# A change to a kernel

A Trainium2 kernel in Tile for eight cores. Each change is traced through the code before it is run; then its result is given, and at the end why.

## The inputs

From the reference program:

~~~python
kernel_name = 'mk_seq_preln_d1_jaxref_r4_71c0b6'
~~~

The reference program's inputs, by name, type and shape, before any split over the cores:

~~~text
L0_attn_X: bfloat16 [8, 512, 256]
L0_attn_Wq: bfloat16 [256, 1024]
L0_attn_Wk: bfloat16 [256, 256]
L0_attn_Wv: bfloat16 [256, 256]
L0_attn_Wo: bfloat16 [1024, 256]
L0_ffn_ln1_g: bfloat16 [256]
L0_ffn_ln1_b: bfloat16 [256]
L0_ffn_w1: bfloat16 [1024, 256]
L0_ffn_b1: bfloat16 [1024]
L0_ffn_ln2_g: bfloat16 [1024]
L0_ffn_ln2_b: bfloat16 [1024]
L0_ffn_w2: bfloat16 [256, 1024]
L0_ffn_b2: bfloat16 [256]
~~~

## The kernel

This version passes the check below.

~~~python
from contextlib import ExitStack
import ml_dtypes
import numpy as np
import concourse.bass as bass
from concourse import mybir
from concourse.libnrt import PhysicalAddress, get_dma_mask_from_physical, logical_to_physical_core_id
BF = mybir.dt.bfloat16
F32 = mybir.dt.float32
ALU = mybir.AluOpType
ACT = mybir.ActivationFunctionType
AX = mybir.AxisListType
ET = mybir.EngineType
NT = 7
QW = 55
KW = 122
EPS = 1e-5
BIG = 1e30
def input_shard_spec():
    return {"L0_attn_X": (("core_a", "core_b", "hbm"), None, None)}
def bcast(ap, dims):
    return bass.AP(tensor=ap.tensor, offset=ap.offset, ap=[ap.ap[0]] + dims)
def kernel(tc, ins, outs):
    nc = tc.nc
    x = ins["L0_attn_X"]
    out = outs[0]
    q = np.arange(64)[:, None]
    k = np.arange(128)[None, :]
    ok0 = k <= q
    ok1 = (k <= q + 64) & ((k < 4) | (k >= q + 1))
    j = k - 4
    ok2 = (j < 0) | ((q <= j) & (j <= q + 63))
    ml = np.stack([np.where(o, 0.0, -BIG) for o in (ok0, ok1, ok2)], 1)
    ml = np.concatenate([ml, ml], 0).astype(ml_dtypes.bfloat16)
    qq = np.arange(512)[:, None]
    kk_ = np.arange(512)[None, :]
    mf = np.where((kk_ <= qq) & ((kk_ < 4) | (kk_ >= qq - 63)), 0.0, -3e38).astype(ml_dtypes.bfloat16)
    ident_d = nc.inline_tensor(np.eye(128).astype(ml_dtypes.bfloat16), name="ident_c")
    ml_d = nc.inline_tensor(ml.reshape(128, 384), name="maskl_c")
    mf_d = nc.inline_tensor(mf, name="maskf_c")
    with (
        tc.sbuf_pool(name="const", bufs=1) as cp,
        tc.sbuf_pool(name="work", bufs=2) as wp,
        tc.psum_pool(name="psum", bufs=1) as pp,
        ExitStack() as es,
    ):
        xt = cp.tile([128, 4, 256], BF, name="xt")
        xv = x[0].rearrange("(i p) d -> p i d", p=128)
        nc.sync.dma_start(out=xt[:, 0:2, :], in_=xv[:, 0:2, :])
        nc.scalar.dma_start(out=xt[:, 2:4, :], in_=xv[:, 2:4, :])
        ident = cp.tile([128, 128], BF, name="ident")
        nc.scalar.dma_start(out=ident[:], in_=ident_d[:, :])
        wk = cp.tile([128, 2, 256], BF, name="wk")
        wv = cp.tile([128, 2, 256], BF, name="wv")
        wq = cp.tile([128, 2, 1024], BF, name="wq")
        nc.scalar.dma_start(out=wk[:], in_=ins["L0_attn_Wk"].rearrange("(k p) n -> p k n", p=128))
        wqv = ins["L0_attn_Wq"].rearrange("(k p) (cc half c d) -> k cc half p c d", p=128, cc=2, half=2, c=4)
        wqd = wq[:].rearrange("p k (cc c half d) -> k cc half p c d", cc=2, half=2, c=4)
        for cc in range(2):
            for half in range(2):
                for kk in range(2):
                    nc.sync.dma_start(out=wqd[kk, cc, half], in_=wqv[kk, cc, half])
        nc.scalar.dma_start(out=wv[:], in_=ins["L0_attn_Wv"].rearrange("(k p) n -> p k n", p=128))
        maskl = cp.tile([128, 3, 128], BF, name="maskl")
        nc.sync.dma_start(out=maskl[:].rearrange("p a b -> p (a b)"), in_=ml_d[:, :])
        pid = nc.gpsimd.partition_id()
        own = cp.tile([128, 512], BF, name="own")
        og = cp.tile([128, 2], BF, name="og")
        nc.gpsimd.dma_start(out=own[:, 0:256], in_=ins["L0_ffn_w1"][bass.ds(pid * 128, 128), :])
        vecs = cp.tile([32, 128], BF, name="vecs")
        nc.vector.memset(vecs[:], 0.0)
        for name, r0, n in (
            ("ln1_g", 0, 2),
            ("ln1_b", 2, 2),
            ("b1", 4, 8),
            ("ln2_g", 12, 8),
            ("ln2_b", 20, 8),
        ):
            nc.sync.dma_start(
                out=vecs[r0 : r0 + n, :],
                in_=ins["L0_ffn_" + name].rearrange("(n p) -> n p", p=128),
            )
        b2row = cp.tile([1, 256], BF, name="b2row")
        nc.sync.dma_start(out=b2row[:], in_=ins["L0_ffn_b2"].rearrange("(o n) -> o n", o=1))
        wo = cp.tile([128, 8, 256], BF, name="wo")
        wov = ins["L0_attn_Wo"].rearrange("(cc half c d) n -> cc half d c n", cc=2, half=2, c=4, d=64)
        for cc in range(2):
            for half in range(2):
                nc.sync.dma_start(
                    out=wo[half * 64 : half * 64 + 64, cc * 4 : cc * 4 + 4, :], in_=wov[cc, half]
                )
        maskf = cp.tile([128, 4, 512], BF, name="maskf")
        nc.sync.dma_start(out=maskf[:], in_=mf_d.rearrange("(i p) n -> p i n", p=128))
        ones = cp.tile([128, 128], BF, name="ones")
        nc.vector.memset(ones[:], 1.0)
        ones32 = cp.tile([128, 128], F32, name="ones32")
        nc.vector.memset(ones32[:], 1.0)
        mhalf = cp.tile([128, 2], F32, name="mhalf")
        nc.vector.memset(mhalf[:], -0.5)
        xT = cp.tile([128, 2, 520], BF, name="xT")
        qT = cp.tile([128, 8, 520], BF, name="qT")
        kp = cp.tile([128, 2, 520], BF, name="kp")
        vn = cp.tile([128, 4, 4, 65], BF, name="vn")
        v = cp.tile([128, 8, 4, 65], BF, name="v")
        rall = cp.tile([128, 9, 2, 4], F32, name="rall")
        w2g = cp.tile([128, 8, 256], BF, name="w2g")
        for t in (xT[:, :, 512:520], qT[:, :, 512:520], kp[:, :, 512:520]):
            nc.vector.memset(t, 0.0)
        for t in (vn[:, :, :, 64:65], rall[:]):
            nc.vector.memset(t, 1.0)
        def warm(n):
            wt = pp.tile([128, 512], F32, name="warm", tag="s", bufs=2)
            for i in range(n):
                nc.tensor.matmul(
                    wt[:], lhsT=ones[:], rhs=bcast(ones[:, 0:1], [[0, 4], [1, 128]]), start=True, stop=True
                )
        wall = cp.tile([128, 8, 772], BF, name="wall")
        mineW = cp.tile([128, 772], BF, name="mineW")
        aall = cp.tile([128, 8, 2], F32, name="aall")
        every = [cp.tile([128, 8, 256], BF, name="every%d" % i) for i in range(4)]
        mine = [cp.tile([128, 256], BF, name="mine%d" % i) for i in range(4)]
        cl = es.enter_context(
            tc.collective(
                replica_groups=[list(range(8))],
                shared_outs=[aall[:], wall[:]] + [e[:] for e in every],
                sems=6,
            )
        )
        st4 = cp.tile([128, 4, 6], F32, name="st4")
        mv4 = cp.tile([128, 4, 2], F32, name="mv4")
        rs4 = cp.tile([128, 4], F32, name="rs4")
        xn = cp.tile([128, 4, 256], BF, name="xn")
        def norm1_stats():
            for h in range(2):
                for i in (2 * h, 2 * h + 1):
                    nc.vector.bn_stats(out=st4[:, i, :], in_=xt[:, i, :])
                for i in (2 * h, 2 * h + 1):
                    nc.vector.bn_aggr(out=mv4[:, i, :], in_=st4[:, i, :])
                rs = rs4[:, 2 * h : 2 * h + 2]
                nc.vector.tensor_scalar(
                    out=rs, in0=mv4[:, 2 * h : 2 * h + 2, 1], scalar1=EPS, scalar2=None, op0=ALU.add
                )
                nc.gpsimd.tensor_tensor(out=rs, in0=rs, in1=mhalf[:], op=ALU.pow)
                if h == 1:
                    nc.gpsimd.dma_start(
                        out=own[:, 256:512].rearrange("p (c h) -> p c h", c=2),
                        in_=ins["L0_ffn_w2"].rearrange("(c p) h -> p c h", p=128)[:, :, bass.ds(pid * 128, 128)],
                    )
        def norm1(h):
            pT = pp.tile([128, 2, 256], BF, name="pT", tag="s", bufs=2)
            for e in range(2):
                i = 2 * h + e
                nc.vector.tensor_scalar(
                    out=xn[:, i, :],
                    in0=xt[:, i, :],
                    scalar1=mv4[:, i, 0:1],
                    scalar2=rs4[:, i : i + 1],
                    op0=ALU.subtract,
                    op1=ALU.mult,
                )
                for c in range(2):
                    nc.tensor.transpose(
                        pT[:, c, e * 128 : e * 128 + 128], xn[:, i, c * 128 : c * 128 + 128], ident[:]
                    )
            dst = xT[:, :, h * 256 : h * 256 + 256]
            if h == 0:
                nc.scalar.copy(out=dst, in_=pT[:])
            else:
                nc.vector.tensor_copy(out=dst, in_=pT[:])
        def queries(h, c):
            pq = pp.tile([128, 2, 256], F32, name="pq", tag="o" if h == 0 and c < 4 else "y", bufs=2)
            for e in range(2):
                for kk in range(2):
                    nc.tensor.matmul(
                        pq[:, e, :],
                        lhsT=wq[:, kk, (c + e) * 128 : (c + e) * 128 + 128],
                        rhs=xT[:, kk, h * 256 : h * 256 + 256],
                        start=kk == 0,
                        stop=kk == 1,
                    )
            dst = qT[:, c : c + 2, h * 256 : h * 256 + 256]
            if h == 1 or c % 4 == 0:
                nc.scalar.copy(out=dst, in_=pq[:])
            else:
                nc.vector.tensor_copy(out=dst, in_=pq[:])
        kA = cp.tile([128, 2, NT, KW], BF, name="kA")
        def keys():
            for cc in range(2):
                pk = pp.tile([128, 512], F32, name="pk", tag="s", bufs=2)
                for kk in range(2):
                    nc.tensor.matmul(
                        pk[:],
                        lhsT=wk[:, kk, cc * 128 : cc * 128 + 128],
                        rhs=xT[:, kk, 0:512],
                        start=kk == 0,
                        stop=kk == 1,
                    )
                if cc == 0:
                    nc.scalar.copy(out=kp[:, cc, 0:512], in_=pk[:])
                else:
                    nc.vector.tensor_copy(out=kp[:, cc, 0:512], in_=pk[:])
            for cc in range(2):
                nc.vector.tensor_copy(out=kA[:, cc, :, 0:4], in_=bcast(kp[:, cc, 0:4], [[0, NT], [1, 4]]))
                nc.vector.tensor_copy(
                    out=kA[:, cc, :, 4:KW], in_=bcast(kp[:, cc, 65:66], [[QW, NT], [1, 118]])
                )
        def vals(t2):
            pv = pp.tile([128, 2, 4, 64], F32, name="pv", tag="o", bufs=2)
            for e in range(2):
                t = t2 * 2 + e
                for kk in range(2):
                    nc.tensor.matmul(
                        pv[:, e, :, :],
                        lhsT=xT[:, kk, t * 128 : t * 128 + 128],
                        rhs=wv[:, kk, :],
                        start=kk == 0,
                        stop=kk == 1,
                    )
            dst = vn[:, t2 * 2 : t2 * 2 + 2, :, 0:64]
            if t2 == 0:
                nc.scalar.copy(out=dst, in_=pv[:])
            else:
                nc.vector.tensor_copy(out=dst, in_=pv[:])
        def windows():
            nc.sync.dma_start(
                out=v[0:4, 1:8].rearrange("p t a b -> p t (a b)"), in_=bcast(vn[0:4, 0], [[0, 7], [1, 260]])
            )
            for t in range(1, 8):
                a = 65 + QW * (t - 1)
                b = min(a + 118, 512)
                m = (a // 128 + 1) * 128
                for lo, hi in ((a, m), (m, b)):
                    if lo < hi:
                        r = 4 + lo - a
                        nc.sync.dma_start(
                            out=v[r : r + hi - lo, t].rearrange("p a b -> p (a b)"),
                            in_=vn[lo % 128 : lo % 128 + hi - lo, lo // 128].rearrange("p a b -> p (a b)"),
                        )
        yT = cp.tile([128, 8, 520], BF, name="yT")
        units = [(0, 0, 64, 0, 64), (0, 1, 128, 64, 64)] + [
            (t, 2, KW - t // 7, 73 + QW * t, QW) for t in range(1, 8)
        ]
        def scores(ui):
            t, mi, nk, q0, nq = units[ui]
            ps = pp.tile([128, 2, 512], F32, name="ps_s", tag="s", bufs=2)
            for half in range(2):
                hs = slice(half * 64, half * 64 + nq)
                nc.tensor.matmul(
                    ps[0:nk, half, 0 : 8 * nq],
                    lhsT=maskl[hs, mi, 0:nk],
                    rhs=bcast(ident[hs, half * 64 : half * 64 + 1], [[0, 8], [1, nq]]),
                    start=True,
                    stop=False,
                )
            for cc in range(2):
                for half in range(2):
                    hs = slice(half * 64, half * 64 + 64)
                    nc.tensor.matmul(
                        ps[0:nk, half, cc * 4 * nq : (cc + 1) * 4 * nq],
                        lhsT=kp[hs, cc, 0:nk] if t == 0 else kA[hs, cc, t - 1, 0:nk],
                        rhs=qT[hs, cc * 4 : cc * 4 + 4, q0 : q0 + nq],
                        start=False,
                        stop=cc == 1,
                    )
            p = wp.tile([128, 2, 512], BF, name="p", bufs=3)
            nc.scalar.activation(
                out=p[0:nk, :, 0 : 8 * nq], in_=ps[0:nk, :, 0 : 8 * nq], func=ACT.Exp, scale=0.125
            )
            return p
        yns = {}
        def values(ui, pm):
            t, mi, nk, q0, nq = units[ui]
            yn = wp.tile([128, 2, 2, 2, 64], BF, name="yn", bufs=4)
            yns[ui] = yn
            pos = []
            if ui >= 7:
                both = pp.tile([128, 2, 512], F32, name="po_s", tag="s", bufs=2)
            for cc in range(2):
                if ui >= 7:
                    po = both[:, cc, 0:260].rearrange("p (a b d) -> p a b d", a=2, b=2)
                else:
                    po = pp.tile([128, 2, 2, 65], F32, name="po", tag="o", bufs=2)
                pos.append(po)
                for half in range(2):
                    for hp in range(2):
                        o = cc * 4 * nq + hp * 2 * nq
                        nc.tensor.matmul(
                            po[0 : 2 * nq, hp, half, :],
                            lhsT=pm[0:nk, half, o : o + 2 * nq],
                            rhs=(v[0:nk, t] if t else vn[0:nk, 0])[:, cc * 2 + half, :],
                            start=True,
                            stop=True,
                        )
            for cc in range(2):
                nc.vector.reciprocal(
                    out=rall[0 : 2 * nq, ui, cc, :].rearrange("p (a b) -> p a b", a=2),
                    in_=pos[cc][0 : 2 * nq, :, :, 64],
                )
            for cc in range(2):
                nc.vector.tensor_tensor(
                    out=yn[0 : 2 * nq, cc].rearrange("p a b d -> p (a b) d"),
                    in0=pos[cc][0 : 2 * nq].rearrange("p a b d -> p (a b) d")[:, :, 0:64],
                    in1=bcast(rall[0 : 2 * nq, ui, cc, :], [[1, 4], [0, 64]]),
                    op=ALU.mult,
                )
        def turn(ui):
            t, mi, nk, q0, nq = units[ui]
            yn = yns[ui]
            py = pp.tile([128, 8 * 64], BF, name="py", tag="y", bufs=2)
            for cc in range(2):
                for hp in range(2):
                    o = (cc * 4 + hp * 2) * nq
                    nc.tensor.transpose(
                        py[:, o : o + 2 * nq],
                        yn[0 : 2 * nq, cc, hp].rearrange("p b d -> p (b d)"),
                        ident[0 : 2 * nq, 0 : 2 * nq],
                    )
            dst = yT[:, :, q0 : q0 + nq]
            pv = py[:, 0 : 8 * nq].rearrange("p (c q) -> p c q", q=nq)
            if ui == 8:
                nc.vector.tensor_copy(out=dst, in_=pv)
            else:
                nc.scalar.copy(out=dst, in_=pv)
        av = cp.tile([128, 2], F32, name="av")
        vc = cp.tile([128, 32], F32, name="vc")
        vcb = cp.tile([128, 32], BF, name="vcb")
        def ternary_sums():
            asum = cp.tile([128, 2], F32, name="asum")
            junk = cp.tile([128, 512], BF, name="junk")
            for i in range(2):
                fs = slice(i * 256, i * 256 + 256)
                nc.vector.scalar_tensor_tensor(
                    out=junk[:, fs],
                    in0=own[:, fs],
                    scalar=-1.0,
                    in1=own[:, fs],
                    op0=ALU.mult,
                    op1=ALU.max,
                    accum_out=asum[:, i : i + 1],
                )
            cl.remote_dma_broadcast_einops(
                aall[:], asum[:], remote_sem=cl.sems[4], repeat="R p f -> S p R f"
            )
            cl.wait_inc(cl.sems[4], 16, acquire=[aall[:]])
        def ternary_weights():
            pa = pp.tile([128, 8, 2], F32, name="pa", tag="y", bufs=2)
            nc.tensor.matmul(
                pa[:].rearrange("p r w -> p (r w)"),
                lhsT=ones32[:],
                rhs=aall[:].rearrange("p r w -> p (r w)"),
                start=True,
                stop=True,
            )
            thr = cp.tile([128, 4], F32, name="thr")
            nc.vector.tensor_reduce(
                out=av[:], in_=pa[:].rearrange("p r w -> p w r"), axis=AX.X, op=ALU.add
            )
            nc.vector.tensor_scalar(
                out=av[:], in0=av[:], scalar1=1.0 / 262144, scalar2=1e-5, op0=ALU.mult, op1=ALU.max
            )
            nc.vector.tensor_scalar(out=thr[:, 0:2], in0=av[:], scalar1=0.5, scalar2=None, op0=ALU.mult)
            nc.vector.tensor_scalar(out=thr[:, 2:4], in0=av[:], scalar1=-0.5, scalar2=None, op0=ALU.mult)
            lo = cp.tile([128, 512], BF, name="lo")
            hi = cp.tile([128, 512], BF, name="hi")
            hls.extend([lo, hi, thr])
        def ternary_split(i):
            lo, hi, thr = hls
            fs = slice(i * 256, i * 256 + 256)
            nc.gpsimd.tensor_scalar(
                out=lo[:, fs], in0=own[:, fs], scalar1=thr[:, 2 + i : 3 + i], scalar2=None, op0=ALU.is_lt
            )
        def ternary_join(i):
            lo, hi, thr = hls
            fs = slice(i * 256, i * 256 + 256)
            nc.vector.scalar_tensor_tensor(
                out=hi[:, fs], in0=own[:, fs], scalar=thr[:, i : i + 1], in1=lo[:, fs], op0=ALU.is_gt, op1=ALU.subtract
            )
        hls = []
        def ternary_turn():
            hi = hls[1]
            pw = pp.tile([128, 512], BF, name="pw", tag="y", bufs=2)
            for c in range(4):
                nc.tensor.transpose(pw[:, c * 128 : c * 128 + 128], hi[:, c * 128 : c * 128 + 128], ident[:])
            nc.scalar.copy(out=mineW[:, 0:512], in_=pw[:])
            ogf = cp.tile([128, 2], F32, name="ogf")
            nc.vector.tensor_scalar(out=ogf[:], in0=og[:], scalar1=av[:, 1:2], scalar2=None, op0=ALU.mult)
            nc.vector.tensor_copy(out=og2[:], in_=ogf[:])
            nc.vector.tensor_scalar(
                out=mineW[:, 512:768], in0=mineW[:, 256:512], scalar1=ogf[:, 0:1], scalar2=None, op0=ALU.mult
            )
        og2 = cp.tile([128, 2], BF, name="og2")
        def ternary_send():
            pcol = pp.tile([128, 2, 2], F32, name="pcol", tag="y", bufs=2)
            for c in range(2):
                nc.tensor.matmul(
                    pcol[:, c, :],
                    lhsT=mineW[:, 256 + c * 128 : 384 + c * 128],
                    rhs=og2[:],
                    start=True,
                    stop=True,
                )
            nc.vector.tensor_copy(out=mineW[:, 768:772], in_=pcol[:].rearrange("p c k -> p (c k)"))
            cl.remote_dma_broadcast_einops(
                wall[:], mineW[:], remote_sem=cl.sems[5], repeat="R p f -> S p R f"
            )
            cl.wait_inc(cl.sems[5], 16, acquire=[wall[:]])
        bfull = cp.tile([128, 256], F32, name="bfull")
        gs = cp.tile([128, 256], F32, name="gs")
        def vectors():
            pvec = pp.tile([128, 32], BF, name="pvec", tag="y", bufs=2)
            nc.tensor.transpose(pvec[:], vecs[:], ident[0:32, 0:32])
            nc.vector.tensor_copy(out=vc[:], in_=pvec[:])
            nc.vector.tensor_copy(out=vcb[:], in_=vc[:])
        cs = cp.tile([128, 4], BF, name="cs")
        def row_sums():
            csf = cp.tile([128, 4], F32, name="csf")
            nc.vector.tensor_reduce(
                out=csf[:], in_=wall[:, :, 768:772].rearrange("p r k -> p k r"), axis=AX.X, op=ALU.add
            )
            nc.vector.tensor_copy(out=cs[:], in_=csf[:])
        def rows():
            pgb = pp.tile([128, 2, 256], F32, name="pgb", tag="y", bufs=2)
            for w in range(2):
                for c in range(2):
                    cols = slice(c * 128, c * 128 + 128)
                    nc.tensor.matmul(
                        pgb[:, w, cols],
                        lhsT=bcast(cs[:, c * 2 + w : c * 2 + w + 1], [[0, 128]]),
                        rhs=ident[:],
                        start=True,
                        stop=w == 0,
                    )
                    if w:
                        nc.tensor.matmul(
                            pgb[:, w, cols], lhsT=ones[0:1, :], rhs=b2row[:, cols], start=False, stop=True
                        )
            nc.scalar.activation(out=gs[:], in_=pgb[:, 0, :], func=ACT.Copy, scale=1.0 / 1024)
            nc.scalar.copy(out=bfull[:], in_=pgb[:, 1, :])
        def center(eng, jjs):
            for jj in jjs:
                eng.tensor_tensor(
                    out=w2g[:, jj, :], in0=wall[:, jj, 512:768], in1=gs[:], op=ALU.subtract
                )
        yT4 = yT[:, :, 0:512].rearrange("p c (i q) -> p c i q", q=128)
        x2 = cp.tile([128, 4, 256], F32, name="x2")
        zz = cp.tile([128, 4, 256], BF, name="zz")
        hT = cp.tile([128, 2, 512], BF, name="hT")
        uT = cp.tile([128, 8, 4, 129], BF, name="uT")
        nc.vector.memset(uT[:, :, :, 128:129], 1.0)
        pos = {}
        mvs = {}
        mv2 = cp.tile([128, 2], F32, name="mv2")
        rs2 = cp.tile([128, 1], F32, name="rs2")
        def project(i, cs=range(8)):
            if 0 in cs:
                pos[0] = pp.tile([128, 256], F32, name="pw_o", tag="y", bufs=2)
                nc.tensor.matmul(pos[0][:], lhsT=ident[:], rhs=xt[:, i, :], start=True, stop=False)
            for c in cs:
                nc.tensor.matmul(pos[0][:], lhsT=yT4[:, c, i, :], rhs=wo[:, c, :], start=False, stop=c == 7)
        def stats(i):
            po = pos[0]
            st = wp.tile([128, 6], F32, name="st", bufs=4)
            if i == 2:
                mv, rs = mv2, rs2
            else:
                mv = wp.tile([128, 2], F32, name="mv", bufs=4)
                rs = wp.tile([128, 1], F32, name="rs", bufs=4)
            nc.vector.bn_stats(out=st[:], in_=po[:])
            nc.vector.bn_aggr(out=mv[:], in_=st[:])
            nc.vector.tensor_scalar(
                out=rs[:], in0=mv[:, 1:2], scalar1=1.0 + EPS, scalar2=EPS * EPS, op0=ALU.mult, op1=ALU.add
            )
            nc.gpsimd.tensor_tensor(out=rs[:], in0=rs[:], in1=mhalf[:, 0:1], op=ALU.pow)
            mvs[0] = (mv, rs)
        def keep(i, eng):
            if eng is nc.scalar:
                eng.copy(out=x2[:, i, :], in_=pos[0][:])
            else:
                eng.tensor_copy(out=x2[:, i, :], in_=pos[0][:])
        def standard(i, src):
            mv, rs = (mv2, rs2) if i == 2 else mvs[0]
            nc.vector.tensor_scalar(
                out=zz[:, i, :], in0=src, scalar1=mv[:, 0:1], scalar2=rs[:], op0=ALU.subtract, op1=ALU.mult
            )
        def addb(i):
            nc.gpsimd.tensor_tensor(out=x2[:, i, :], in0=x2[:, i, :], in1=bfull[:], op=ALU.add)
        def turn_hidden(tiles):
            n = len(tiles) * 128
            ts = slice(tiles[0] * 128, tiles[0] * 128 + n)
            pz = pp.tile([128, 2, 256], BF, name="pz", tag="o" if n > 128 else "y", bufs=2)
            for c in range(2):
                for e, i in enumerate(tiles):
                    nc.tensor.transpose(
                        pz[:, c, e * 128 : e * 128 + 128], zz[:, i, c * 128 : c * 128 + 128], ident[:]
                    )
            for c in range(2):
                nc.vector.tensor_scalar(
                    out=hT[:, c, ts],
                    in0=pz[:, c, 0:n],
                    scalar1=vc[:, c : c + 1],
                    scalar2=vc[:, 2 + c : 3 + c],
                    op0=ALU.mult,
                    op1=ALU.add,
                )
        def gelu_table():
            nc.scalar.activation(out=junk1[:], in_=ones32[0:1, 0:1], func=ACT.Gelu)
        junk1 = cp.tile([1, 1], F32, name="junk1")
        def hidden(tiles, jjs=range(8)):
            n = len(tiles) * 128
            ts = slice(tiles[0] * 128, tiles[0] * 128 + n)
            for jj in jjs:
                pu = pp.tile([128, 256], F32, name="pu", tag="so"[jj % 2] if n > 128 else "oyo"[jj % 3] if tiles[0] == 3 else "o", bufs=2)
                for c in range(2):
                    nc.tensor.matmul(
                        pu[:, 0:n],
                        lhsT=wall[:, jj, c * 128 : c * 128 + 128],
                        rhs=hT[:, c, ts],
                        start=c == 0,
                        stop=c == 1,
                    )
                nc.scalar.activation(
                    out=uT[:, jj, tiles[0] : tiles[0] + len(tiles), 0:128],
                    in_=pu[:, 0:n].rearrange("p (e q) -> p e q", q=128),
                    func=ACT.Gelu,
                    scale=av[:, 0:1],
                    bias=vc[:, 4 + jj : 5 + jj],
                )
        def guard():
            ok = cp.tile([128, 72], F32, name="ok")
            cnt = cp.tile([128, 1], F32, name="cnt")
            rf = rall[:].rearrange("p a b c -> p (a b c)")
            nc.vector.tensor_scalar(out=ok[:], in0=rf, scalar1=1e-30, scalar2=None, op0=ALU.is_gt)
            nc.vector.scalar_tensor_tensor(
                out=ok[:], in0=rf, scalar=1e30, in1=ok[:], op0=ALU.is_lt, op1=ALU.mult, accum_out=cnt[:]
            )
            return cnt
        def verdict(cnt):
            bad = cp.tile([1, 1], mybir.dt.int32, name="bad")
            pc = pp.tile([1, 1], F32, name="pc", tag="s", bufs=2)
            nc.tensor.matmul(pc[:], lhsT=cnt[:], rhs=ones32[:, 0:1], start=True, stop=True)
            nc.vector.tensor_scalar(
                out=bad[:], in0=pc[:], scalar1=128 * 72 - 0.5, scalar2=None, op0=ALU.is_lt
            )
            return bad
        def redo(bad):
            flag = nc.values_load(
                bad[0:1, 0:1], engines=[ET.PE, ET.DVE, ET.Activation, ET.Pool, ET.SP], min_val=0, max_val=1
            )
            with tc.If(flag > 0):
                vp = cp.tile([128, 4, 2, 128], BF, name="vp")
                for t in range(4):
                    pv = pp.tile([128, 256], F32, name="pvf", tag="o", bufs=2)
                    for kk in range(2):
                        nc.tensor.matmul(
                            pv[:],
                            lhsT=xT[:, kk, t * 128 : t * 128 + 128],
                            rhs=wv[:, kk, :],
                            start=kk == 0,
                            stop=kk == 1,
                        )
                    nc.vector.tensor_copy(out=vp[:, t].rearrange("p a b -> p (a b)"), in_=pv[:])
                kf = cp.tile([128, 512], BF, name="kf")
                vf = cp.tile([128, 4, 128], BF, name="vf")
                with tc.For_i(0, 2) as cc:
                    nc.vector.tensor_copy(out=kf[:], in_=kp[:, bass.ds(cc, 1), 0:512])
                    nc.vector.tensor_copy(out=vf[:], in_=vp[:, :, bass.ds(cc, 1), :])
                    with tc.For_i(0, 4) as c4:
                        with tc.For_i(0, 4) as i:
                            exact(kf, vf, cc * 4 + c4, i)
                with tc.For_i(0, 2) as i:
                    ii = bass.ds(i, 1)
                    project(ii)
                    stats(ii)
                    keep(ii, nc.vector)
                    standard(ii, x2[:, ii, :])
                project(2)
                stats(2)
                keep(2, nc.vector)
                turn_hidden([0, 1])
                hidden([0, 1], range(4))
        def exact(kf, vf, c, i):
            qf = wp.tile([128, 128], BF, name="qf", bufs=2)
            qv = qT[:, :, 0:512].rearrange("p c (i q) -> p c i q", q=128)
            nc.vector.tensor_copy(out=qf[:], in_=qv[:, bass.ds(c, 1), bass.ds(i, 1), :])
            for half in range(2):
                hs = slice(half * 64, half * 64 + 64)
                ps = pp.tile([128, 512], F32, name="psf", tag="o", bufs=2)
                nc.tensor.matmul(ps[:], lhsT=qf[hs, :], rhs=kf[hs, :], start=True, stop=True)
                sm = wp.tile([128, 512], F32, name="smf", bufs=2)
                mx = wp.tile([128, 4], F32, name="mxf", bufs=2)
                pr = wp.tile([128, 512], BF, name="prf", bufs=2)
                pt = wp.tile([128, 4, 128], BF, name="ptf", bufs=2)
                nc.vector.tensor_tensor(out=sm[:], in0=ps[:], in1=maskf[:, bass.ds(i, 1), :], op=ALU.add)
                nc.vector.tensor_reduce(out=mx[:, 0:1], in_=sm[:], axis=AX.X, op=ALU.max)
                nc.vector.tensor_scalar(
                    out=mx[:, 1:2], in0=mx[:, 0:1], scalar1=-0.125, scalar2=None, op0=ALU.mult
                )
                nc.scalar.activation(
                    out=sm[:], in_=sm[:], func=ACT.Exp, scale=0.125, bias=mx[:, 1:2], accum_out=mx[:, 2:3]
                )
                nc.vector.reciprocal(out=mx[:, 3:4], in_=mx[:, 2:3])
                nc.vector.tensor_scalar(
                    out=pr[:], in0=sm[:], scalar1=mx[:, 3:4], scalar2=None, op0=ALU.mult
                )
                pq = pp.tile([128, 4, 128], BF, name="pqf", tag="y", bufs=2)
                for t in range(4):
                    nc.tensor.transpose(pq[:, t, :], pr[:, t * 128 : t * 128 + 128], ident[:])
                nc.vector.tensor_copy(out=pt[:], in_=pq[:])
                po = pp.tile([128, 128], F32, name="pof", tag="y", bufs=2)
                for t in range(4):
                    nc.tensor.matmul(po[:], lhsT=vf[:, t, :], rhs=pt[:, t, :], start=t == 0, stop=t == 3)
                yv = yT[hs, :, 0:512].rearrange("p c (i q) -> p c i q", q=128)
                nc.vector.tensor_copy(out=yv[:, bass.ds(c, 1), bass.ds(i, 1), :], in_=po[hs, :])
        def final_gram(pg, i, jjs=range(8)):
            for jj in jjs:
                nc.tensor.matmul(
                    pg, lhsT=uT[:, jj, i, 0:128], rhs=uT[:, jj, i, :], start=jj == 0, stop=jj == 7
                )
        def final_out(pf, i, jjs=range(8)):
            for jj in jjs:
                nc.tensor.matmul(
                    pf, lhsT=uT[:, jj, i, 0:128], rhs=w2g[:, jj, :], start=jj == 0, stop=jj == 7
                )
        def final_stats(pgs):
            sc = wp.tile([128, 5, 2], F32, name="sc", bufs=4)
            n = len(pgs)
            for k, pg in enumerate(pgs):
                jk = wp.tile([128, 128], F32, name="jk", bufs=2)
                nc.vector.tensor_scalar(
                    out=sc[:, 1, k : k + 1], in0=pg[:, 128:129], scalar1=1.0 / 1024, scalar2=None, op0=ALU.mult
                )
                nc.vector.scalar_tensor_tensor(
                    out=jk[:],
                    in0=pg[:, 0:128],
                    scalar=1.0 / 1024,
                    in1=ident[:],
                    op0=ALU.mult,
                    op1=ALU.mult,
                    accum_out=sc[:, 0, k : k + 1],
                )
            nc.vector.tensor_tensor(out=sc[:, 2, 0:n], in0=sc[:, 1, 0:n], in1=sc[:, 1, 0:n], op=ALU.mult)
            nc.vector.scalar_tensor_tensor(
                out=sc[:, 3, 0:n], in0=sc[:, 0, 0:n], scalar=EPS, in1=sc[:, 2, 0:n], op0=ALU.add, op1=ALU.subtract
            )
            nc.gpsimd.tensor_tensor(out=sc[:, 4, 0:n], in0=sc[:, 3, 0:n], in1=mhalf[:, 0:n], op=ALU.pow)
            return [sc[:, 4, k : k + 1] for k in range(n)]
        def final_add(pf, rstd, i):
            nc.vector.scalar_tensor_tensor(
                out=mine[i][:], in0=pf, scalar=rstd, in1=x2[:, i, :], op0=ALU.mult, op1=ALU.add
            )
        def send(i):
            ov = out[:, i * 128 : i * 128 + 128, :].rearrange("r p d -> p r d")
            for arm in tc.SwitchCoreId([ET.Pool, ET.SP]):
                lg = arm.logical
                rank = lg % 8
                if rank == 0:
                    n = 0
                    for r in range(1, 8):
                        s = logical_to_physical_core_id(lg + r, arm.node_id_4, trn_type="TRN2")
                        n += bin(get_dma_mask_from_physical(s, arm.pa.phys)).count("1")
                    nc.sync.dma_start(out=ov[:, 0, :], in_=mine[i][:])
                    cl.wait_inc(cl.sems[i], n, acquire=[every[i][:]])
                    nc.sync.dma_start(out=ov[:, 1:8, :], in_=every[i][:, 1:8, :])
                else:
                    dst = PhysicalAddress.from_phys(
                        logical_to_physical_core_id(lg - rank, arm.node_id_4, trn_type="TRN2")
                    )
                    cl.remote_dma(
                        every[i][:, rank, :],
                        mine[i][:],
                        remote_sem=cl.sems[i],
                        pid=dst.pnc,
                        routing_id=dst.rid,
                        dma_engine_mask=get_dma_mask_from_physical(arm.pa.phys, dst.phys),
                    )
        with tc.manual_schedule():
            warm(10)
            norm1_stats()
            for k, name in enumerate(("ln2_g", "ln2_b")):
                nc.gpsimd.dma_start(
                    out=og[:, k : k + 1],
                    in_=ins["L0_ffn_" + name].rearrange("(p o) -> p o", o=1)[bass.ds(pid * 128, 128), :],
                )
            norm1(0)
            norm1(1)
            queries(0, 0)
            queries(0, 2)
            queries(0, 4)
            queries(0, 6)
            ternary_sums()
            keys()
            vals(0)
            ps = {}
            for ui in range(9):
                ps[ui] = scores(ui)
                if ui == 0:
                    vals(1)
                    windows()
                if ui == 1:
                    ternary_weights()
                    ternary_split(0)
                    ternary_split(1)
                if ui < 4:
                    queries(1, ui * 2)
                if ui == 2:
                    vectors()
                    ternary_join(0)
                    ternary_join(1)
                if ui == 3:
                    ternary_turn()
                if ui == 4:
                    ternary_send()
                    project(0, range(4))
                if ui == 5:
                    project(0, range(4, 8))
                if ui == 6:
                    keep(0, nc.scalar)
                if ui == 7:
                    row_sums()
                    project(1)
                    stats(1)
                if ui >= 1:
                    values(ui - 1, ps[ui - 1])
                if ui == 8:
                    rows()
                if ui >= 2:
                    turn(ui - 2)
                if ui == 5:
                    stats(0)
                if ui == 6:
                    standard(0, x2[:, 0, :])
                if ui == 7:
                    keep(1, nc.scalar)
            standard(1, x2[:, 1, :])
            center(nc.gpsimd, [0, 1, 2, 3])
            values(8, ps[8])
            turn(7)
            gelu_table()
            turn_hidden([0, 1])
            project(2)
            keep(2, nc.scalar)
            cnt = guard()
            turn(8)
            bad = verdict(cnt)
            stats(2)
            hidden([0, 1], range(4))
        redo(bad)
        with tc.manual_schedule():
            standard(2, x2[:, 2, :])
            project(3)
            hidden([0, 1], [4, 5])
            turn_hidden([2])
            center(nc.gpsimd, [4, 5])
            center(nc.vector, [6])
            stats(3)
            center(nc.gpsimd, [7])
            hidden([0, 1], range(6, 8))
            pf01 = pp.tile([128, 2, 512], F32, name="pf01", tag="s", bufs=2)
            pg01 = pp.tile([128, 2, 512], F32, name="pg01", tag="s", bufs=2)
            gs01 = [pg01[:, e, 0:129] for e in range(2)]
            for jj in range(8):
                if jj in (3, 6):
                    hidden([2], [jj // 3 - 1])
                for e in range(2):
                    final_gram(gs01[e], e, [jj])
            standard(3, pos[0][:])
            rstd01 = final_stats(gs01)
            nc.vector.tensor_tensor(out=x2[:, 3, :], in0=pos[0][:], in1=bfull[:], op=ALU.add)
            addb(0)
            addb(1)
            fill = [(e, jj) for e in range(2) for jj in range(8)]
            for jj in range(2, 8):
                hidden([2], [jj])
                for e, k in fill[(jj - 2) * 2 : (jj - 1) * 2]:
                    final_out(pf01[:, e, 0:256], e, [k])
                if jj == 3:
                    turn_hidden([3])
            hidden([3], [0, 1, 2])
            for e, k in fill[12:]:
                final_out(pf01[:, e, 0:256], e, [k])
            for e in range(2):
                final_add(pf01[:, e, 0:256], rstd01[e], e)
            send(0)
            addb(2)
            send(1)
            pfg2 = pp.tile([128, 2, 512], F32, name="pfg2", tag="s", bufs=2)
            pf2, pg2 = pfg2[:, 0, 0:256], pfg2[:, 1, 0:129]
            pg3 = pp.tile([128, 129], F32, name="pg", tag="y", bufs=2)
            pf3 = pp.tile([128, 256], F32, name="pf", tag="s", bufs=2)
            hidden([3], [3])
            final_gram(pg2, 2, range(3))
            final_out(pf2, 2, range(3))
            hidden([3], [4])
            final_gram(pg2, 2, range(3, 6))
            final_out(pf2, 2, range(3, 6))
            hidden([3], [5, 6])
            final_gram(pg2, 2, range(6, 8))
            final_out(pf2, 2, range(6, 8))
            rstd2 = final_stats([pg2])
            hidden([3], [7])
            final_gram(pg3[:], 3, range(7))
            final_out(pf3[:], 3, range(2))
            final_gram(pg3[:], 3, [7])
            final_add(pf2, rstd2[0], 2)
            rstd3 = final_stats([pg3])
            send(2)
            final_out(pf3[:], 3, range(2, 8))
            final_add(pf3[:], rstd3[0], 3)
            send(3)
~~~

## The check

Each version is built for the chip and then run in the instruction-level simulator with its race detector on. The run must end, and the outputs must be finite and agree with the reference within bounds. A version can fail by a data race, a semaphore race, a deadlock, NaN or inf, wrong values, a read of memory that it has not written, or a refusal by the build. The simulator fills memory that was never written with NaN and refuses most reads of bytes that still belong to an earlier tile. Tile gives a tile its slot at its first write; tiles of one tag take their slots in the order in which the code first writes them, while other ready work may be reordered; a deadlock over slots is found when the kernel is built.

## Change 1, to the kernel above

~~~diff
--- before.py
+++ after.py
@@ -448,22 +448,20 @@
         nc.vector.memset(uT[:, :, :, 128:129], 1.0)
         pos = {}
         mvs = {}
-        mv2 = cp.tile([128, 2], F32, name="mv2")
-        rs2 = cp.tile([128, 1], F32, name="rs2")
-        def project(i, cs=range(8)):
+        def project(i, cs=range(8), into=None):
+            if into is not None:
+                pos[0] = into
+            elif 0 in cs:
+                pos[0] = pp.tile([128, 256], F32, name="pw_o", tag="y", bufs=2)
             if 0 in cs:
-                pos[0] = pp.tile([128, 256], F32, name="pw_o", tag="y", bufs=2)
                 nc.tensor.matmul(pos[0][:], lhsT=ident[:], rhs=xt[:, i, :], start=True, stop=False)
             for c in cs:
                 nc.tensor.matmul(pos[0][:], lhsT=yT4[:, c, i, :], rhs=wo[:, c, :], start=False, stop=c == 7)
         def stats(i):
             po = pos[0]
             st = wp.tile([128, 6], F32, name="st", bufs=4)
-            if i == 2:
-                mv, rs = mv2, rs2
-            else:
-                mv = wp.tile([128, 2], F32, name="mv", bufs=4)
-                rs = wp.tile([128, 1], F32, name="rs", bufs=4)
+            mv = wp.tile([128, 2], F32, name="mv", bufs=4)
+            rs = wp.tile([128, 1], F32, name="rs", bufs=4)
             nc.vector.bn_stats(out=st[:], in_=po[:])
             nc.vector.bn_aggr(out=mv[:], in_=st[:])
             nc.vector.tensor_scalar(
@@ -477,7 +475,7 @@
             else:
                 eng.tensor_copy(out=x2[:, i, :], in_=pos[0][:])
         def standard(i, src):
-            mv, rs = (mv2, rs2) if i == 2 else mvs[0]
+            mv, rs = mvs[0]
             nc.vector.tensor_scalar(
                 out=zz[:, i, :], in0=src, scalar1=mv[:, 0:1], scalar2=rs[:], op0=ALU.subtract, op1=ALU.mult
             )
@@ -541,7 +539,7 @@
                 out=bad[:], in0=pc[:], scalar1=128 * 72 - 0.5, scalar2=None, op0=ALU.is_lt
             )
             return bad
-        def redo(bad):
+        def redo(bad, po2):
             flag = nc.values_load(
                 bad[0:1, 0:1], engines=[ET.PE, ET.DVE, ET.Activation, ET.Pool, ET.SP], min_val=0, max_val=1
             )
@@ -572,9 +570,7 @@
                     stats(ii)
                     keep(ii, nc.vector)
                     standard(ii, x2[:, ii, :])
-                project(2)
-                stats(2)
-                keep(2, nc.vector)
+                project(2, into=po2)
                 turn_hidden([0, 1])
                 hidden([0, 1], range(4))
         def exact(kf, vf, c, i):
@@ -737,72 +733,77 @@
             gelu_table()
             turn_hidden([0, 1])
             project(2)
-            keep(2, nc.scalar)
+            po2 = pos[0]
             cnt = guard()
             turn(8)
             bad = verdict(cnt)
+            hidden([0, 1], range(4))
+        redo(bad, po2)
+        with tc.manual_schedule():
+            pos[0] = po2
             stats(2)
-            hidden([0, 1], range(4))
-        redo(bad)
-        with tc.manual_schedule():
+            keep(2, nc.scalar)
+            addb(0)
+            addb(1)
+            center(nc.gpsimd, [4, 5])
             standard(2, x2[:, 2, :])
             project(3)
             hidden([0, 1], [4, 5])
             turn_hidden([2])
-            center(nc.gpsimd, [4, 5])
-            center(nc.vector, [6])
+            center(nc.vector, [6, 7])
             stats(3)
-            center(nc.gpsimd, [7])
             hidden([0, 1], range(6, 8))
-            pf01 = pp.tile([128, 2, 512], F32, name="pf01", tag="s", bufs=2)
-            pg01 = pp.tile([128, 2, 512], F32, name="pg01", tag="s", bufs=2)
-            gs01 = [pg01[:, e, 0:129] for e in range(2)]
+            pf0 = pp.tile([128, 256], F32, name="pf", tag="s", bufs=2)
+            pfg1 = pp.tile([128, 2, 512], F32, name="pfg", tag="s", bufs=2)
+            pf1, pg1 = pfg1[:, 0, 0:256], pfg1[:, 1, 0:129]
+            pg0 = pp.tile([128, 129], F32, name="pg", tag="y", bufs=2)
             for jj in range(8):
                 if jj in (3, 6):
                     hidden([2], [jj // 3 - 1])
-                for e in range(2):
-                    final_gram(gs01[e], e, [jj])
+                final_gram(pg0[:], 0, [jj])
+                final_gram(pg1, 1, [jj])
             standard(3, pos[0][:])
-            rstd01 = final_stats(gs01)
-            nc.vector.tensor_tensor(out=x2[:, 3, :], in0=pos[0][:], in1=bfull[:], op=ALU.add)
-            addb(0)
-            addb(1)
-            fill = [(e, jj) for e in range(2) for jj in range(8)]
+            rstd01 = final_stats([pg0[:], pg1])
             for jj in range(2, 8):
                 hidden([2], [jj])
-                for e, k in fill[(jj - 2) * 2 : (jj - 1) * 2]:
-                    final_out(pf01[:, e, 0:256], e, [k])
+                if jj < 6:
+                    final_out(pf0[:], 0, range(2 * jj - 4, 2 * jj - 2))
                 if jj == 3:
                     turn_hidden([3])
-            hidden([3], [0, 1, 2])
-            for e, k in fill[12:]:
-                final_out(pf01[:, e, 0:256], e, [k])
-            for e in range(2):
-                final_add(pf01[:, e, 0:256], rstd01[e], e)
+                if jj == 6:
+                    final_add(pf0[:], rstd01[0], 0)
+                if jj >= 6:
+                    final_out(pf1, 1, range(2 * jj - 12, 2 * jj - 10))
             send(0)
+            nc.vector.tensor_tensor(out=x2[:, 3, :], in0=pos[0][:], in1=bfull[:], op=ALU.add)
             addb(2)
-            send(1)
-            pfg2 = pp.tile([128, 2, 512], F32, name="pfg2", tag="s", bufs=2)
+            pfg2 = pp.tile([128, 2, 512], F32, name="pfg", tag="s", bufs=2)
             pf2, pg2 = pfg2[:, 0, 0:256], pfg2[:, 1, 0:129]
             pg3 = pp.tile([128, 129], F32, name="pg", tag="y", bufs=2)
+            hidden([3], [0, 1])
+            final_out(pf1, 1, range(4, 8))
+            final_add(pf1, rstd01[1], 1)
+            send(1)
             pf3 = pp.tile([128, 256], F32, name="pf", tag="s", bufs=2)
+            hidden([3], [2])
+            final_gram(pg2, 2)
             hidden([3], [3])
-            final_gram(pg2, 2, range(3))
             final_out(pf2, 2, range(3))
             hidden([3], [4])
-            final_gram(pg2, 2, range(3, 6))
             final_out(pf2, 2, range(3, 6))
-            hidden([3], [5, 6])
-            final_gram(pg2, 2, range(6, 8))
+            rstd2 = final_stats([pg2])
+            hidden([3], [5])
             final_out(pf2, 2, range(6, 8))
-            rstd2 = final_stats([pg2])
+            hidden([3], [6])
+            final_gram(pg3[:], 3, range(4))
+            final_out(pf3[:], 3, range(2))
             hidden([3], [7])
-            final_gram(pg3[:], 3, range(7))
-            final_out(pf3[:], 3, range(2))
-            final_gram(pg3[:], 3, [7])
             final_add(pf2, rstd2[0], 2)
-            rstd3 = final_stats([pg3])
             send(2)
-            final_out(pf3[:], 3, range(2, 8))
+            final_gram(pg3[:], 3, range(4, 6))
+            final_out(pf3[:], 3, range(2, 5))
+            final_gram(pg3[:], 3, range(6, 8))
+            rstd3 = final_stats([pg3[:]])
+            final_out(pf3[:], 3, range(5, 8))
             final_add(pf3[:], rstd3[0], 3)
             send(3)
~~~

### Trace

1. The hunks in order.
 - `project` gains `into`. `mv2`/`rs2` go, and `stats`/`standard` use rotating `mv`/`rs` and `mvs[0]`.
 - `redo(bad, po2)` now calls `project(2, into=po2)`; its `stats(2)` and `keep(2, nc.vector)` go.
 - Block one keeps `po2 = pos[0]` (tag "y") live and drops `keep(2, nc.scalar)` and `stats(2)`.
 - Block two opens with `pos[0] = po2`, `stats(2)`, `keep(2)`, `addb(0)`, `addb(1)`. Center 7 moves to vector.
 - Tiles 0 and 1 now use `pf0` ("s"), `pfg1` ("s", two banks) and `pg0` ("y"). `final_out` is redistributed over the loops, and the `x2[:, 3, :]` add moves behind `send(0)`.
 - The tail for tiles 2 and 3 is reordered, `pf3`/`pfg2` stay on "s", and `pg3` stays on "y".

2. `project`. With `range(4)`, 0 is in `cs`, so a new tile is made. With `range(4, 8)` both branches are skipped and `pos[0]` is kept, as tile 0 needs. With `into=po2`, `start=True` on the ident matmul clears the bank's bits, so the redone sum starts fresh, and c=7 stops it. Closed.

3. Does removing `mv2`/`rs2` give a tile the wrong statistics? The order is `stats(0)` at ui 5, `standard(0)` at 6, `stats(1)` at 7, then `standard(1)`. In `redo`, each trip runs `stats(ii)` and then `standard(ii)`, leaving `mvs[0]` at a branch tile. Block two runs `stats(2)` before `standard(2)`, then `stats(3)` before `standard(3)`. Every read follows its own write on both paths. Each `mv` is done after one `standard`, so four buffers are plenty.

4. PSUM total. "s" has 2 slots of [128,2,512] fp32, 4 KiB each, so 4 banks. "o" has 2 banks (`pq` 2 KiB, `po` 1040 B). "y" has 2 banks. That is 8 of 8, and no new tile is larger than its tag's slot.

5. "y" through `redo`: `po2` now holds one of two slots, so does the branch starve? `py` from `turn(8)` is freed by its DVE copy, leaving slot B. In `exact`, the four transposes fill `pqf` in B and `tensor_copy(out=pt[:], in_=pq[:])` is its last reader. `pof` then takes B, and the copy into `yv` is its last reader. Half 1 repeats this. No instruction needs `pqf` and `pof` together, since the `pof` matmuls read `pt` in SBUF. `project(ii)` takes B and is freed by `stats` and `keep`; `standard(ii, x2[...])` reads SBUF. `turn_hidden([0, 1])` has n=256 and uses "o"; `hidden` uses "s" and "o". One free slot suffices on the first, middle and last trip.

6. Does `po2` hold the right sum on both paths? Untaken branch: block one's `project(2)` reads `yT` columns 256 to 383. Unit 6 starts at 73+275=348 and ends at 403, and `turn(7)` has already been issued, so those columns are written. Taken branch: all of `yT` that `project` reads is rewritten before `project(2, into=po2)`. Its accessors are tracked by Tile through the tile, as those of `x2`, which the branch also writes, are. `stats(2)` and `keep(2)` then read it after the `If`. Nothing else in the branch needs tile 2's `x2`.

7. "y" in block two. `po2` sits in one slot and `project(3)` takes B. `turn_hidden([2])` (n=128, "y") needs `po2`'s slot. Its readers are bn_stats on DVE and the copy on ACT, both queued ahead of anything dependent on `pz`. `pg0` takes the slot after `pz`'s DVE reads. `pz` for tile 3 at jj=3 takes `pg0`'s slot after `final_stats`, which is issued before the loop. `project(3)`'s tile stays live until the moved `x2[:, 3, :]` add; that add precedes `hidden([3], [0, 1])`, whose jj=1 uses "y".
 In `"oyo"[jj % 3]`, jj=1, 4 and 7 take "y". `pg3` is first written after jj=6, so the first writes go pu1, pu4, `pg3`, pu7. Only `pg3` is held long, and pu7 gets the other slot. No wait points forward.

8. "s" in block two. The pu tiles of jj=4 and 6 are freed by Gelu. `pfg1` is first written in the gram loop, and `pf0` at jj=2. `pfg2` is first written by `final_gram(pg2, 2)`, needing `pf0` freed by `final_add(pf0[:], ...)` at jj=6, earlier on DVE. `pf3` follows, needing `pfg1` freed by `final_add(pf1, ...)`, also earlier. Is DVE blocked before those adds? The `x2[:, 3, :]` add waits only on `project(3)` and `bfull`. No cycle.

9. Coverage of the sums. `pf0`: jj=2 to 5 give 0–2, 2–4, 4–6, 6–8. `pf1`: jj=6 gives 0–2, jj=7 gives 2–4, then `range(4, 8)`. `pf2`: 0–3, 3–6, 6–8. `pf3`: 0–2, 2–5, 5–8. `pg3`: 0–4, 4–6, 6–8, with the last after `hidden([3], [7])`. `pg2` is complete after all of `hidden([2])`: jj 0 and 1 inside the gram loop, 2 to 7 after. Each has one start at jj=0 and one stop at 7.

10. Do open groups clear one another? The Trainium skill's PSUM page says a `first_mm` clears the whole 2 KiB bank over the quadrants written. `pf1` is columns 0–255 of the first 2 KiB, and `pg1` starts at byte 2048, the next bank. `pf2`/`pg2` likewise. `pg0`, `pf0`, `pg3` and `pf3` have their own slots. No two groups share a bank.

11. `x2` and `w2g`. `addb(0)` and `addb(1)` run after the branch has possibly rewritten `x2`, after `standard(0)` and `standard(1)`, and after `rows()` wrote `bfull`. `addb(2)` follows `keep(2)` and `standard(2)`, and precedes `final_add(pf2, ...)`. Tile 3 is written whole before `final_add(pf3[:], ...)`. `w2g` 0–3, 4–5 and 6–7 are all issued before the first `final_out`. GpSimd operands here are SBUF only.

12. `final_stats([pg0[:], pg1])` slices access patterns of 129 columns, as `pg[:, 128:129]` needs; `[pg3[:]]` is likewise legal. Sends keep order 0 to 3, each after its `final_add`, and each `sems[i]` is used once. Rank 0's waits depend on senders that wait on nothing from rank 0, so moving `rstd3` behind `send(2)` costs time only.

13. Forecast: no fault was met. The riskiest new access is the `po2` bank held across the conditional, rewritten inside it and read after; it closes because `exact` and `project(ii)` need only one "y" slot at a time and `start=True` restarts the sum. The remaining doubt is the builder's treatment of a live PSUM slot around loops inside the branch. A pass is expected.

Verdict before the run: it passes the check (chance of passing: 82 in 100).

### Result

The version deadlocked.

~~~text
concourse.bass_interp.DeadlockException: Deadlock detected!
Tile pqf_815 (needed by I-763, BassTileLoopBlock from kernel.py::561) is waiting for a slot of tag 'y' of pool 'psum' (bufs=2); only 1 of that tag's slots is held (by pw_o_688), but this control-flow block can't start until as many are free as its body uses.
If the tiles on a line above must be live at the same time, raise bufs= for their tag or give some of them another tag.
Core 0, ins I-851, BassTileLoopBlock from kernel.py::567 deadlocked waiting for instruction I-850, InstTensorCopy from kernel.py::608 to complete in instruction I-851
Core 0, ins I-851, BassTileLoopBlock from kernel.py::567 deadlocked waiting for instruction I-826, InstTensorCopy from kernel.py::608 to complete in instruction I-851
Core 0, ins I-851, BassTileLoopBlock from kernel.py::567 deadlocked waiting for instruction I-790, BassTileBranchHintPlaceholder from kernel.py::565 to start in instruction I-851
Core 0, ins I-851, BassTileLoopBlock from kernel.py::567 deadlocked waiting for instruction I-779, BassTileBranchHintPlaceholder from kernel.py::564 to start in instruction I-851
Core 0, ins I-851, BassTileLoopBlock from kernel.py::567 deadlocked waiting for instruction I-768, BassTileBranchHintPlaceholder from kernel.py::561 to start in instruction I-851
Core 0, ins I-851, BassTileLoopBlock from kernel.py::567 deadlocked waiting for instruction I-765, BassTileBranchHintPlaceholder from kernel.py::561 to start in instruction I-851
Core 0, ins I-851, BassTileLoopBlock from kernel.py::567 deadlocked waiting for instruction I-792, BassTileBranchHintPlaceholder from kernel.py::565 to start in instruction I-851
Core 0, ins I-851, BassTileLoopBlock from kernel.py::567 deadlocked waiting for instruction I-781, BassTileBranchHintPlaceholder from kernel.py::564 to start in instruction I-851
Core 0, ins I
~~~

## Trying a fix

The message says that `pqf_815`, needed by loop block I-763 (line 561), waits for a 'y' slot while `pw_o_688` holds one. By their spacing, lines 561, 564 and 565 are likely the `cc`, `c4` and `i` loops around `exact`, and 567 the `ii` loop, I-851, which waits for the copies of line 608. `exact` puts `pqf` and `pof` on "y", so the loop wants both slots before it starts. `po2 = pos[0]` keeps one until `stats(2)` and `keep(2, nc.scalar)` after the branch, which come after the loop. The message is cut after this. A repair must leave the nested loops no "y" tile. Tag "s" has two slots, free once earlier `pu` and `pc` readers finish; "o" already serves `psf`. Moving both tiles there keeps `po2` in PSUM as intended; `project(ii)` needs only one "y" slot.

~~~diff
--- before.py
+++ after.py
@@ -598,9 +598,9 @@
                     out=pr[:], in0=sm[:], scalar1=mx[:, 3:4], scalar2=None, op0=ALU.mult
                 )
-                pq = pp.tile([128, 4, 128], BF, name="pqf", tag="y", bufs=2)
+                pq = pp.tile([128, 4, 128], BF, name="pqf", tag="s", bufs=2)
                 for t in range(4):
                     nc.tensor.transpose(pq[:, t, :], pr[:, t * 128 : t * 128 + 128], ident[:])
                 nc.vector.tensor_copy(out=pt[:], in_=pq[:])
-                po = pp.tile([128, 128], F32, name="pof", tag="y", bufs=2)
+                po = pp.tile([128, 128], F32, name="pof", tag="s", bufs=2)
                 for t in range(4):
                     nc.tensor.matmul(po[:], lhsT=vf[:, t, :], rhs=pt[:, t, :], start=t == 0, stop=t == 3)
~~~

The nested loops then need two "s" and two "o" slots, and nothing live across the branch holds either tag. The `ii` loop needs one "y" slot beside `po2`. Both moved tiles fit a 4 KiB slot, so PSUM stays at eight banks. The remaining risk is a rule that counts slots for the whole `If`, or a second fault in the reordered tail, where slot order on "y" and "s" shows no cycle. Chance of passing: 84 in 100.

The patched version passed the check.

The run confirms that the build's slot demand is met and that the reordered tail passes; the patched version was not run on a chip. It does not show whether the branch was taken. The patch cures the fault for the check, keeps `po2` in PSUM and gives up no line of the change. "A repair must leave the nested loops no "y" tile" is too strong: ending `po2` before the branch would also free both slots.

## Why change 1 failed

The rule that decides the case comes from the message: a control-flow block "can't start until as many are free as its body uses", so the chance to run `pqf` and `pof` through one slot in turn did not lower this loop's demand: with one of the two slots held it could not start. Before the change, `keep(2, nc.scalar)` and `stats(2)` stood ahead of `redo(bad)`, and the branch had its own readers for its own `project(2)`. No "y" tile had to outlive the loops.

On a chip. The build stops while the instructions are being ordered, so no program exists and nothing reaches a chip.

The trace in hindsight. Step 5 went wrong. It found the right tile, tag and block, but ended with "One free slot suffices on the first, middle and last trip." It counted slots as straight-line code would use them, letting `pof` take the slot that `pqf` frees after `nc.vector.tensor_copy(out=pt[:], in_=pq[:])`. It did not ask whether a loop block inside an `If` obtains its slots one by one or all before it starts. The printed sign was the change's own removal of the reads of tile 2 ahead of the branch, which left a "y" tile live across loops that had been built with both slots free.

Step 13 named this place as the riskiest and left the builder's treatment as the remaining doubt. It still repeats step 5's false reason when it says that the access closes because `exact` and `project(ii)` "need only one "y" slot at a time". That holds for `project(ii)`, not for the loop block that calls `exact`. Steps 4, 7 and 8, on the bank total and the slot order of block two, agree with the run of the patched version. Step 12 says too much in "senders that wait on nothing from rank 0": what they send depends on `aall` and `wall`, and so on rank 0's broadcasts. Rank 0 issues those before its first `send`, so no cycle follows.

To carry over. When a change keeps a pool tile live across an `If` or `For_i` whose body does not use that tile, as the loops around `exact` do not use `po2`, add its slot to all the slots of that tag that the block's body uses and compare the sum with `bufs`, because the message shows that the block starts only when that many are free, even where the body could reuse one slot in turn.
